# A change to a kernel

A Trainium2 kernel in raw Bass. Each change is traced through the code before it is run; then its result is given, and at the end why.

## The inputs

From the reference program:

~~~python
kernel_name = 'mk_gnn_resnorm_d2_gnn_r32_2d070c'
~~~

The reference program's inputs, by name, type and shape:

~~~text
x: float32 [3125, 64]
src: int32 [53125]
dst: int32 [53125]
edge_attr_3: float32 [53125, 3]
edge_attr_64: float32 [53125, 64]
L0_gnn_W: float32 [8, 64, 64]
L0_gnn_root: float32 [64, 64]
L0_gnn_gamma: float32 [64]
L0_gnn_beta: float32 [64]
L1_gnn_W1: float32 [64, 128]
L1_gnn_b1: float32 [128]
L1_gnn_W2: float32 [128, 64]
L1_gnn_b2: float32 [64]
L1_gnn_bn_gamma: float32 [64]
L1_gnn_bn_beta: float32 [64]
~~~

## The kernel

This version passes the check below. Parts that the changes do not touch are left out, as marked.

~~~python
from contextlib import ExitStack
import concourse.bass as bass
from concourse import mybir
F32 = mybir.dt.float32
I32 = mybir.dt.int32
U8 = mybir.dt.uint8
F8 = mybir.dt.float8e4
BF16 = mybir.dt.bfloat16
ALU = mybir.AluOpType
ACT = mybir.ActivationFunctionType
AX = mybir.AxisListType
def gnn_two_layers(nc, x, src, dst, ea3, ea64, wk_d, root_d, gamma0, beta0,
                   w1_d, b1_d, w2_d, b2_d, gamma1, beta1, out):
    P = 128
    N, C = x.shape
    E = src.shape[0]
    NK = wk_d.shape[0]
    HID = w1_d.shape[1]
    D = ea3.shape[1]
    SLOTS = 4
    CH = 8
    T = -(-E // (P * CH * SLOTS)) * CH * SLOTS
    NCH = T // CH
    AHEAD = SLOTS
    GATHERED = CH * 16
    WIN = 12
    KIN = NK + 1
    ZW = KIN * WIN
    RW = CH * WIN
    NR = -(-(N + WIN) // RW)
    NPAD = NR * RW
    PN = 125
    NT = N // PN
# ... lines 34 to 40 left out
    PAIRS = NT * WIN
    NA = -(-(N + WIN) // 4) * 4
    MB = 3
# ... lines 44 to 50 stand in the diff
    EPS = 1e-5
    assert N == PN * NT and NB <= 4 and BLK == 4 and D == 3 and NK == 8 and NAB == 7
    assert 0 <= LASTROWS < TB and P == 2 * C and HID == P and FULL == T - 1
    ctx = ExitStack()
    with ctx:
        def sb(name, shape, dt=F32):
            return ctx.enter_context(nc.sbuf_tensor(name, shape, dt))
        def sem(name):
            return ctx.enter_context(nc.semaphore(name))
        adj = sb("adj", [P, NT, NA], U8)
        src_col = sb("src_col", [P, T + AHEAD * CH], I32)
        idx = sb("idx", [P, SLOTS, CH], I32)
        dst_col = sb("dst_col", [P, T])
        rel = sb("rel", [P, T + CH])
        comb = sb("comb", [P, T + CH])
        srcp = sb("srcp", [P, T + CH])
# ... lines 67 to 73 stand in the diff
                 BLK * P, BLK * P, N]
        ends = [sum(sizes[:n + 1]) for n in range(len(sizes))]
        lead = NT * NA // 4 - ends[-1]
# ... lines 77 to 86 left out
        whot = sb("whot", [P, 2, CH, ZW])
        ohp = sb("ohp", [P, 2, CH, PN], BF16)
        pair = sb("pair", [P, 2, CH, PAIRS], BF16)
        rows = sb("rows", [P, SLOTS, CH, P])
        z_sb = sb("z_sb", [P, CH, KIN, WIN])
        agg = sb("agg", [P, 2, NPAD])
# ... lines 93 to 97 left out
        ident = sb("ident", [P, P])
        ones = sb("ones", [P, P])
# ... lines 100 to 109 left out
        sq = whot[0:PN, :, :, :].rearrange("p s t w -> p (s t w)")[:, 0:NT * C].rearrange("p (t c) -> p t c", c=C)
# ... lines 111 to 114 left out
        mean = sb("mean", [PN, C])
        var = sb("var", [PN, C])
        std = sb("std", [PN, C])
        scale = sb("scale", [PN, C])
        ln_sum = sb("ln_sum", [PN, NT])
        ln_mean = sb("ln_mean", [PN, NT])
# ... lines 121 to 130 stand in the diff
        fb_whot = rows[:, 1, :, :].rearrange("p t c -> p (t c)")[:, 0:CH * ZW].rearrange(
            "p (t k w) -> p t k w", k=KIN, w=WIN)
        table = basis[0:PN, :, :].rearrange("p t k -> p (t k)").bitcast(BF16)[:, 0:NT * SPLIT * C].rearrange(
            "p (t c) -> p t c", c=SPLIT * C)
        x1_dram = nc.dram_tensor("x1_scratch", (N, C), F32).ap()
        ps = ctx.enter_context(nc.psum_tensor("ps", [P, 8, 512], F32))
        z_ps, t_ps, m_ps = ps[:, 0:2, :], ps[:, 2:4, :], ps[:, 4:4 + MB, :]
        iota_ps = ps[:, 7, 0:PAIRS]
        hot_ps = ps[:, 7, 304:304 + RW]
        pads_set = sem("pads_set")
# ... lines 141 to 146 stand in the diff
        src_col_ready, dst_col_ready, basis_in = sem("src_col_ready"), sem("dst_col_ready"), sem("basis_in")
        base_ready = sem("base_ready")
        base_spread, missed_ready, missed_summed, flag_ready = (
            sem("base_spread"), sem("missed_ready"), sem("missed_summed"), sem("flag_ready"))
        over_ready, over_summed, over_flag_ready = sem("over_ready"), sem("over_summed"), sem("over_flag_ready")
        xt_turned, xt_ready, xroot_done, xroot_ready = (
            sem("xt_turned"), sem("xt_ready"), sem("xroot_done"), sem("xroot_ready"))
        idx_ready = sem("idx_ready")
        begun = sem("begun")
        gathered = [sem(f"gathered{s}") for s in range(SLOTS)]
        ea_loaded = [sem(f"ea_loaded{s}") for s in range(SLOTS)]
# ... lines 158 to 165 stand in the diff
        fb_idx_ready = [sem("fb0_idx_ready"), sem("fb1_idx_ready")]
        fb_w, fb_t = [sem("fb0_w"), sem("fb1_w")], [sem("fb0_t"), sem("fb1_t")]
        fb_step, fb_added = [sem("fb0_step"), sem("fb1_step")], [sem("fb0_added"), sem("fb1_added")]
# ... lines 169 to 185 left out
        table_ready, adj_summed = sem("table_ready"), sem("adj_summed")
# ... lines 187 to 197 left out
        def _(sp):
            sp.wait_ge(pads_set, 3)
            def load_rows(tile, d, loaded, per):
                lead = (BLK - 1) * P * P
                view = d if per == 1 else d.rearrange("e d -> (e d)")
# ... lines 203 to 215 left out
            sp.dma_start(w1[C:P, :], w1_d).then_inc(weights_loaded, 16)
            sp.dma_start(w2[:, :], w2_d).then_inc(weights_loaded, 16)
            sp.dma_start(b1[:, :], b1_d.rearrange("(p a) -> p a", a=1)).then_inc(weights_loaded, 16)
# ... lines 219 to 221 left out
            def load_ea(c, s):
                sp.wait_ge(z_done, c * 2 + 2)
                sp.dma_start(rows[:, s, :, C:P], ea64_full[:, bass.ds(c * CH, CH), :]).then_inc(ea_loaded[s], 16)
# ... lines 225 to 227 left out
            for s in range(SLOTS - 1):
                load_ea(NCH - SLOTS + s, s)
            sp.wait_ge(z_done, NCH * 2)
            sp.dma_start(rows[0:REST, SLOTS - 1, CH - 1, C:P], ea64[FULL * P:E, :]).then_inc(ea_rest_loaded, 16)
            sp.wait_ge(ea_rest_loaded, 16)
# ... lines 233 to 239 stand in the diff
                    sp.wait_ge(fb_added[0], t * NR + 1)
                    sp.dma_start(rows[:, 0, 0, C:P], ea64[bass.ds(t * P, P), :]).then_inc(fb_ea, 16)
                sp.wait_ge(fb_added[0], FULL * NR + 1)
                sp.dma_start(rows[0:REST, 0, 0, C:P], ea64[FULL * P:E, :]).then_inc(fb_ea, 16)
            for b in range(NB):
                ts = bank_tiles(b)
                sp.wait_ge(out_ready, b + 1)
                sp.dma_start(node_major(out)[:, ts[0]:ts[-1] + 1, :],
                             res[:, ts[0]:ts[-1] + 1, :]).then_inc(out_stored, 16)
            sp.wait_ge(out_stored, 16 * NB)
        @block.gpsimd
        def _(pool):
            nc.gpsimd.memset(ident[:, :], 0.0).then_inc(pool_step, 1)
            nc.gpsimd.iota(iota_i[:, :], pattern=[[1, PAIRS]], base=0, channel_multiplier=0).then_inc(iota_ready, 1)
# ... lines 254 to 259 stand in the diff
                    pool.wait_ge(idx_ready, c + 1)
                    pool.wait_ge(z_done, c * 2 + 2)
                    pool.sem_inc(begun, 1)
                    for t in range(CH):
                        pool.indirect_dma_start(
                            rows[:, s, t, 0:C], None, x,
                            bass.IndirectOffsetOnAxis(ap=idx[:, s, t:t + 1], axis=0)).then_inc(gathered[s], 16)
            def gather_again(of, layer):
                with pool.Fori(0, T) as t:
                    pool.wait_ge(fb_idx_ready[layer], t + 1)
                    pool.wait_ge(fb_added[layer], t * NR + 1)
                    pool.sem_inc(begun, 1)
                    pool.indirect_dma_start(
# ... lines 273 to 284 stand in the diff
        @block.tensor
        def _(pe):
            pe.wait_ge(ident_ready, 1)
# ... lines 288 to 316 left out
            pe.wait_ge(xt_ready, -(-NT // 4))
            pe.wait_ge(basis_in, 1)
            pe.wait_ge(weights_loaded, 96)
            for b in range(NB):
                for j in bank_tiles(b):
                    last = nc.tensor.matmul(ps[0:PN, b, (j % TPB) * C:(j % TPB + 1) * C],
                                            xt[:, j * PN:(j + 1) * PN], root[:, :], start=True, stop=True)
# ... lines 324 to 368 stand in the diff
                    with pe.Fori(0, NR) as r:
                        n = t * NR + r
                        pe.wait_ge(fb_fetched[0], t * 16 + 16)
                        pe.wait_ge(fb_ea, t * 16 + 16)
                        pe.wait_ge(fb_w[0], n + 1)
                        for half in range(2):
                            last = nc.tensor.matmul(
                                z_ps[:, half, 0:CH // 2 * ZW], rows[:, 0, 0, :],
                                fb_whot[:, half * (CH // 2):(half + 1) * (CH // 2), :, :].rearrange(
# ... lines 378 to 397 stand in the diff
                        pe.wait_ge(wait[layer], b + 1)
                        last = nc.tensor.matmul(ps[0:PN, 6 + n, 0:C], ones[0:PN, 0:PN], bank_sums[:, n, b, :],
# ... lines 400 to 416 stand in the diff
                return ps[low:low + C, b, 0:min(AB, N - b * AB)]
            for tb in range(NB):
                pe.wait_ge(table_ready, tb + 1)
                for j in bank_tiles(tb):
# ... lines 421 to 431 stand in the diff
                n = min(AB, N - b * AB)
                pe.wait_ge(u_act_ready, b + 1)
                pe.wait_ge(u_dve_ready, b + 1)
# ... lines 435 to 438 left out
            for b in range(NB):
                for j in bank_tiles(b):
                    pe.wait_ge(hid_ready, j // 4 + 1)
                    last = nc.tensor.matmul(ps[0:PN, 1 + b, (j % TPB) * C:(j % TPB + 1) * C],
                                            hid[:, j * PN:(j + 1) * PN], w2[:, :], start=True, stop=True)
                last.then_inc(h1_ps_ready, 1)
            batch_sums(1)
# ... lines 446 to 452 stand in the diff
            for g in range(-(-NT // 4)):
                act.wait_ge(xt_turned, g + 1)
                n = min(4, NT - 4 * g) * PN
                nc.scalar.copy(xt[:, 4 * g * PN:4 * g * PN + n], t_ps[0:C, g % 2, 0:n]).then_inc(xt_ready, 1)
            act.wait_ge(xroot_done, 1)
            for b in range(NB):
                ts = bank_tiles(b)
                last = nc.scalar.copy(xroot[:, ts[0]:ts[-1] + 1, :],
# ... lines 461 to 495 stand in the diff
                    nc.scalar.copy(fb_idx[:, 0:1], src_col[:, bass.ds(t, 1)]).then_inc(fb_idx_ready[layer], 1)
                    if layer == 0:
                        with act.Fori(0, NR) as r:
                            n = t * NR + r
                            act.wait_ge(fb_z, n + 1)
                            for half in range(2):
                                m = CH // 2
                                last = nc.scalar.copy(
# ... lines 504 to 510 stand in the diff
            def batch_and_layer_norm(layer):
                for b in range(NB):
                    ts = bank_tiles(b)
# ... lines 514 to 517 left out
                nc.scalar.activation(std[:, :], var[:, :], ACT.Sqrt).then_inc(std_ready[layer], 1)
                if layer == 0:
                    for b in range(NB):
                        ts = bank_tiles(b)
# ... lines 522 to 524 left out
                for b in range(NB):
                    ts = bank_tiles(b)
                    act.wait_ge(ln_centred[layer], b + 1)
                    nc.scalar.activation(sq[:, ts[0]:ts[-1] + 1, :], h[:, ts[0]:ts[-1] + 1, :],
                                         ACT.Square).then_inc(ln_squared[layer], 1)
                act.wait_ge(ln_var_ready[layer], 1)
# ... lines 531 to 545 stand in the diff
                act.wait_ge(hid_ps_ready, b + 1)
                nc.scalar.activation(hid[:, b * AB:b * AB + n], ps[:, (7, 0)[b % 2], 0:n], ACT.Relu,
                                     bias=b1[:, 0:1]).then_inc(hid_ready, 1)
            batch_and_layer_norm(1)
        @block.vector
        def _(dve):
            steps = [0]
            def then_wait(instruction):
                steps[0] += 1
                instruction.then_inc(dve_step, 1)
                dve.wait_ge(dve_step, steps[0])
            nc.vector.memset(src_rows[0:TB, BLK - 1, :], 0).then_inc(pads_set, 1)
# ... lines 558 to 566 stand in the diff
            nc.vector.tensor_copy(src_rows_f[0:TB, BLK - 1, :], src_rows[0:TB, BLK - 1, :]).then_inc(src_f_ready, 1)
            dve.wait_ge(dst_loaded, 48)
# ... lines 569 to 571 left out
            nc.vector.tensor_copy(src_col[:, T:T + AHEAD * CH], ps[:, 4, 0:AHEAD * CH])
            nc.vector.tensor_copy(srcf[:, :], ps[:, 4, 0:T])
# ... lines 574 to 580 stand in the diff
            nc.vector.memset(comb[:, T:T + CH], -1.0)
            nc.vector.memset(srcp[:, T:T + CH], 0.0)
            nc.vector.memset(rel[:, T:T + CH], -1.0)
            dve.wait_ge(src_col_ready, 1)
            then_wait(nc.vector.tensor_scalar(srcj[:, :], srcf[:, :], 1.0 / PN, -0.496, ALU.mult, ALU.add))
            then_wait(nc.vector.tensor_scalar(srcj[:, :], srcj[:, :], MAGIC, -MAGIC, ALU.add, ALU.add))
# ... lines 587 to 591 left out
            then_wait(nc.vector.tensor_tensor(rel[:, 0:T], dst_col[:, :], ps[:, 6, 0:T], ALU.subtract))
            then_wait(nc.vector.scalar_tensor_tensor(out=comb[:, 0:T], in0=srcj[:, :], scalar=float(WIN),
                                                     in1=rel[:, 0:T], op0=ALU.mult, op1=ALU.add))
            then_wait(nc.vector.tensor_scalar(real[:, :], dst_col[:, :], 0.0, None, ALU.is_ge))
# ... lines 596 to 614 left out
            then_wait(nc.vector.tensor_scalar(w_lohi[:, :, :, 0], w_lohi[:, :, :, 1], -1.0, 1.0, ALU.mult, ALU.add))
# ... lines 616 to 618 left out
            then_wait(last)
# ... lines 620 to 622 left out
            then_wait(last)
            dve.wait_ge(iota_ready, 1)
            nc.vector.tensor_copy(iota_f[:, :], iota_i[:, 0:RW])
            then_wait(nc.vector.tensor_copy(iota_ps, iota_i[:, :]))
            def each(v, n):
# ... lines 628 to 693 stand in the diff
                with dve.Fori(0, NR) as r:
                    n = t * NR + r
                    dve.wait_ge(fb_step[layer], n + t + 1)
                    one_hot = nc.vector.tensor_scalar(fb_hot[:, :], iota_f[:, :], fb_rel[:, 0:1], None, ALU.is_equal)
                    one_hot.then_inc(fb_step[layer], 1)
                    dve.wait_ge(fb_step[layer], n + t + 2)
                    if layer == 0:
                        for w in range(CH):
                            last = nc.vector.tensor_tensor(
                                fb_whot[:, w, :, :],
                                fb_hot[:, w * WIN:(w + 1) * WIN].rearrange("p (a n) -> p a n", a=1
                                                                           ).to_broadcast([P, KIN, WIN]),
                                basis[:, bass.ds(t, 1), :].rearrange("p a k -> p k a").to_broadcast([P, KIN, WIN]),
                                ALU.mult)
                        last.then_inc(fb_w[0], 1)
                    else:
                        dve.sem_inc(fb_w[1], 1)
                    nc.vector.tensor_scalar(fb_rel[:, 0:1], fb_rel[:, 0:1], float(-RW), None, ALU.add)
                    dve.wait_ge(fb_t[layer], n + 1)
# ... lines 713 to 719 stand in the diff
                dve.wait_ge(fb_added[0], 1)
                with dve.Fori(0, T) as t:
# ... lines 722 to 728 stand in the diff
            def spread(v, b):
                return v.rearrange("p (a c) -> p a c", a=1).to_broadcast([PN, len(bank_tiles(b)), C])
            def per_node(v, b):
                ts = bank_tiles(b)
                return v[:, ts[0]:ts[-1] + 1].rearrange("p (t a) -> p t a", a=1).to_broadcast([PN, len(ts), C])
            def sum_tiles(of, n, b, done):
                nc.vector.tensor_reduce(bank_sums[:, n, b, :], tiles_of(of, b).rearrange("p t c -> p c t"),
                                        AX.X, ALU.add).then_inc(done, 1)
            def batch_norm(layer, gamma, beta):
                dve.wait_ge(sums_ready[layer], 1)
                then_wait(nc.vector.tensor_scalar(mean[:, :], ps[0:PN, 6, 0:C], 1.0 / N, None, ALU.mult))
# ... lines 740 to 762 left out
            def layer_norm(layer, to, ready):
                for b in range(NB):
                    ts = bank_tiles(b)
# ... lines 766 to 771 left out
                for b in range(NB):
                    ts = bank_tiles(b)
# ... lines 774 to 779 left out
                then_wait(nc.vector.reciprocal(ln_rstd[:, :], ln_std[:, :]))
                dve.wait_ge(ln_centred[layer], NB)
                for b in range(NB):
                    nc.vector.tensor_tensor(tiles_of(to, b), tiles_of(h, b), per_node(ln_rstd, b),
                                            ALU.mult).then_inc(ready, 1)
            for b in range(NB):
                ts = bank_tiles(b)
# ... lines 787 to 790 left out
                then_wait(nc.vector.tensor_scalar(inv, turned[:, :, C], 1.0, None, ALU.max))
                then_wait(nc.vector.reciprocal(inv, inv))
                then_wait(nc.vector.tensor_tensor(tiles_of(h, b), turned[:, :, 0:C], per_node(inv_cnt, b), ALU.mult))
                nc.vector.tensor_tensor(tiles_of(h, b), tiles_of(h, b), tiles_of(xroot, b), ALU.add
# ... lines 795 to 802 stand in the diff
                last = nc.vector.scalar_tensor_tensor(out=tiles_of(x1, b), in0=tiles_of(h, b), scalar=0.0,
                                                      in1=tiles_of(x_nm, b), op0=ALU.max, op1=ALU.add)
            then_wait(last)
# ... lines 806 to 809 left out
            then_wait(last)
            layer_norm(0, x1, x1_ready)
            dve.wait_ge(x1_ready, NB)
            for b in range(NB):
                for part in range(SPLIT):
                    left = x1 if part == 0 else sq
                    kept = tiles_of(table, b)[:, :, part * C:(part + 1) * C]
                    if part < SPLIT - 1:
                        then_wait(nc.vector.tensor_copy(kept, tiles_of(left, b)))
# ... lines 819 to 836 stand in the diff
                dve.wait_ge(h1_ps_ready, b + 1)
                nc.vector.tensor_tensor(tiles_of(h, b),
                                        ps[0:PN, 1 + b, 0:len(ts) * C].rearrange("p (t c) -> p t c", c=C),
                                        spread(vecs[:, 2, :], b), ALU.add).then_inc(h_ready[1], 1)
# ... lines 841 to 845 left out
            then_wait(last)
# ... lines 847 to 849 left out
def kernel(**inputs):
# ... lines 851 to 855 left out
    for name in _INS:
        a = np.ascontiguousarray(inputs[name])
        arrays[f"in_{name}"] = a
        args.append(nc.dram_tensor(f"in_{name}", a.shape, mybir.dt.from_np(a.dtype), kind="ExternalInput").ap())
# ... lines 860 to 863 left out
~~~

## The check

Each version is built for the chip and then run in the instruction-level simulator with its race detector on. The run must end, and the outputs must be finite and agree with the reference within bounds. A version can fail by a data race, a semaphore race, a deadlock, NaN or inf, wrong values, a read of memory that it has not written, or a refusal by the build. The simulator fills memory that was never written with NaN and refuses most reads of bytes that still belong to an earlier tile.

## Change 1, to the kernel above

~~~diff
--- before.py
+++ after.py
@@ -44,7 +44,7 @@
     AB = 4 * PN
     NAB = -(-N // AB)
     SPLIT = 3
-    COUNT_MAX = 7.0
+    HIGH_BITS = -0x0F0F0F10
     COUNT_SCALE = 512.0
     NOWHERE = -8192.0
     MAGIC = 12582912.0
@@ -67,7 +67,7 @@
         missed_row = sb("missed_row", [P, 1])
         missed_any = sb("missed_any", [1, 2], I32)
         base_f = sb("base_f", [1, T + 1])
-        base = sb("base", [1, CH + T], I32)
+        base = sb("base", [1, T], I32)
         basis = sb("basis", [P, T + CH, KIN])
         place = adj[:, :, :].rearrange("p t w -> p (t w)").bitcast(F32)
         sizes = [BLK * P * D, BLK * P, BLK * P, D * T * 2, T * 4, T, T, T, T, T, T,
@@ -121,10 +121,11 @@
         ln_var = sb("ln_var", [PN, NT])
         ln_std = sb("ln_std", [PN, NT])
         ln_rstd = sb("ln_rstd", [PN, NT])
-        over = sb("over", [PN, T])
+        shared = sb("shared", [PN, 2, NT], BF16)
+        ident_h = sb("ident_h", [PN, PN], BF16)
+        over = sb("over", [PN, NT], I32)
+        over_f = sb("over_f", [PN, NT])
         over_row = sb("over_row", [PN, 1])
-        over_junk = sb("over_junk", [PN, PAIRS], BF16)
-        minus_max = sb("minus_max", [P, 1])
         fb_idx = sb("fb_idx", [P, 1], I32)
         fb_rel = sb("fb_rel", [P, 2])
         fb_hot = sb("fb_hot", [P, RW])
@@ -141,6 +142,7 @@
         src_loaded, dst_loaded, ea3_loaded = sem("src_loaded"), sem("dst_loaded"), sem("ea3_loaded")
         x_loaded, weights_loaded, vecs_loaded = sem("x_loaded"), sem("weights_loaded"), sem("vecs_loaded")
         pool_step = sem("pool_step")
+        ident_h_ready = sem("ident_h_ready")
         ident_ready, iota_ready, ones_ready = sem("ident_ready"), sem("iota_ready"), sem("ones_ready")
         src_f_ready, dst_f_ready = sem("src_f_ready"), sem("dst_f_ready")
         src_turned, dst_turned, ea3_turned = sem("src_turned"), sem("dst_turned"), sem("ea3_turned")
@@ -158,8 +160,8 @@
         ea_rest_loaded = sem("ea_rest_loaded")
         hot_ready, whot_ready, oh_ready = sem("hot_ready"), sem("whot_ready"), sem("oh_ready")
         z_done, zsb_ready = sem("z_done"), sem("zsb_ready")
-        t_ready, t_free, added = sem("t_ready"), sem("t_free"), sem("added")
-        m_ready, m_copied, m_free = sem("m_ready"), sem("m_copied"), sem("m_free")
+        t_ready, t_zeroed, added = sem("t_ready"), sem("t_zeroed"), sem("added")
+        m_ready, shared_ready = sem("m_ready"), sem("shared_ready")
         agg_done, adj_kept = sem("agg_done"), sem("adj_kept")
         fb_ea, fb_z, fb_zsb, fb_done = sem("fb_ea"), sem("fb_z"), sem("fb_zsb"), sem("fb_done")
         fb_fetched = [sem("fb0_fetched"), sem("fb1_fetched")]
@@ -233,7 +235,7 @@
             sp.dma_start(rows[:, SLOTS - 1, 0:CH - 1, C:P], ea64_full[:, FULL - CH + 1:FULL, :]).then_inc(
                 ea_loaded[SLOTS - 1], 16)
             sp.wait_ge(flag_ready, 1)
-            flag = sp.value_load(missed_any[0:1, 0:1], min_val=0, max_val=1 << 24)
+            flag = sp.value_load(missed_any[0:1, 0:1], min_val=0, max_val=1 << 30)
             with sp.If(flag > 0):
                 sp.wait_ge(agg_done, 1)
                 with sp.Fori(0, FULL) as t:
@@ -254,6 +256,8 @@
             pool.wait_ge(pool_step, 1)
             nc.gpsimd.affine_select(out=ident[:, :], in_=ident[:, :], compare_op=ALU.not_equal, fill=1.0,
                                     base=0, pattern=[[-1, P]], channel_multiplier=1).then_inc(ident_ready, 1)
+            pool.wait_ge(ident_ready, 1)
+            nc.gpsimd.tensor_copy(ident_h[:, :], ident[0:PN, 0:PN]).then_inc(ident_h_ready, 1)
             with pool.Fori(0, NCH // SLOTS) as i:
                 for s in range(SLOTS):
                     c = i * SLOTS + s
@@ -273,12 +277,12 @@
                         rows[:, 0, 0, 0:C], None, of,
                         bass.IndirectOffsetOnAxis(ap=fb_idx[:, 0:1], axis=0)).then_inc(fb_fetched[layer], 16)
             pool.wait_ge(flag_ready, 1)
-            flag = pool.value_load(missed_any[0:1, 0:1], min_val=0, max_val=1 << 24)
+            flag = pool.value_load(missed_any[0:1, 0:1], min_val=0, max_val=1 << 30)
             with pool.If(flag > 0):
                 pool.wait_ge(agg_done, 1)
                 gather_again(x, 0)
             pool.wait_ge(over_flag_ready, 1)
-            flag1 = pool.value_load(missed_any[0:1, 1:2], min_val=0, max_val=1 << 24)
+            flag1 = pool.value_load(missed_any[0:1, 1:2], min_val=0, max_val=1 << 30)
             with pool.If(flag1 > 0):
                 pool.wait_ge(x1_stored, 16)
                 gather_again(x1_dram, 1)
@@ -324,45 +328,60 @@
             last.then_inc(xroot_done, 1)
             pe.wait_ge(xroot_ready, 1)
             pe.wait_ge(flag_ready, 1)
-            def count_pairs(c, par, t):
-                pe.wait_ge(oh_ready, c * (CH // 2) + (t // 2 + 1))
-                pe.wait_ge(m_free, c * CH + (t + 1 if t >= MB else (2, 3, 1)[t]))
-                nc.tensor.matmul(m_ps[0:PN, t % MB, 0:PAIRS], ohp[:, par, t, :], pair[:, par, t, :],
-                                 start=True, stop=True).then_inc(m_ready, 1)
-            def through_kernels(ts, hot_of, z_of, ready):
-                nc.tensor.matmul(t_ps[:, ts, RW:2 * RW], ones[:, :], hot_of[:, :, NK * WIN:ZW],
-                                 start=True, stop=True)
-                nc.tensor.matmul(t_ps[C:P, ts, 0:RW], ident[C:P, C:P], z_of[C:P, :, NK, :],
+            def count_pairs(g):
+                c, t = g // CH, g % CH
+                pe.wait_ge(oh_ready, c * 2 + t // (CH // 2) + 1)
+                if g >= MB:
+                    pe.wait_ge(adj_kept, g - MB + 1)
+                last = nc.tensor.matmul(m_ps[0:PN, g % MB, 0:PAIRS], ohp[:, c % 2, t, :], pair[:, c % 2, t, :],
+                                        start=True, stop=True)
+                if g == 0:
+                    last.then_inc(m_ready, 1)
+            def add_shared(g):
+                pe.wait_ge(shared_ready, g)
+                nc.tensor.matmul(m_ps[0:PN, g % MB, 0:PAIRS].rearrange("p (j w) -> p j w", w=WIN)[:, :, 0],
+                                 ident_h[:, :], shared[:, (g - 1) % 2, :], start=False, stop=True,
+                                 skip_group_check=True).then_inc(m_ready, 1)
+            def through_kernels(ts, z_of, ready):
+                nc.tensor.matmul(t_ps[0:C, ts, RW:2 * RW], ident[C:P, C:P], z_of[C:P, :, NK, :],
                                  start=True, stop=True)
                 for k in range(NK):
                     last = nc.tensor.matmul(t_ps[0:C, ts, 0:RW], wk[:, k, :], z_of[0:C, :, k, :],
                                             start=(k == 0), stop=(k == NK - 1))
                 last.then_inc(ready, 1)
-            count_pairs(0, 0, 0)
-            count_pairs(0, 0, 1)
-            with pe.Fori(0, NCH // SLOTS) as i:
-                for s in range(SLOTS):
-                    c = i * SLOTS + s
-                    pe.wait_ge(gathered[s], i * GATHERED + GATHERED)
-                    pe.wait_ge(ea_loaded[s], i * 16 + 16)
-                    pe.wait_ge(whot_ready, c + 1)
-                    for t in range(CH):
-                        half = t // (CH // 2)
-                        if t >= 2:
-                            count_pairs(c, s % 2, t)
-                        if t % (CH // 2) == 0:
-                            pe.wait_ge(zsb_ready, c * 2 + (half + 1))
-                        at = (t % (CH // 2)) * ZW
-                        last = nc.tensor.matmul(z_ps[:, half, at:at + ZW], rows[:, s, t, :], whot[:, s % 2, t, :],
-                                                start=True, stop=True)
-                        if t % (CH // 2) == CH // 2 - 1:
-                            last.then_inc(z_done, 1)
-                    count_pairs(c + 1, (s + 1) % 2, 0)
-                    count_pairs(c + 1, (s + 1) % 2, 1)
-                    pe.wait_ge(zsb_ready, c * 2 + 4)
-                    pe.wait_ge(t_free, c + 1)
-                    through_kernels(s % 2, whot[:, s % 2, :, :], z_sb, t_ready)
-            flag = pe.value_load(missed_any[0:1, 0:1], min_val=0, max_val=1 << 24)
+            def count_edges(ts, hot_of):
+                return nc.tensor.matmul(t_ps[C:P, ts, 0:RW], ones[:, 0:C], hot_of[:, :, NK * WIN:ZW],
+                                        start=True, stop=True)
+            pe.wait_ge(ident_h_ready, 1)
+            pe.wait_ge(t_zeroed, 1)
+            count_pairs(0)
+            for c in range(NCH):
+                s = c % SLOTS
+                pe.wait_ge(gathered[s], (c // SLOTS + 1) * GATHERED)
+                pe.wait_ge(ea_loaded[s], (c // SLOTS + 1) * 16)
+                pe.wait_ge(whot_ready, c + 1)
+                for t in range(CH):
+                    g = c * CH + t
+                    half = t // (CH // 2)
+                    if g + 1 < T and (t > 0 or c == 0):
+                        count_pairs(g + 1)
+                    if t % (CH // 2) == 0 and c > 0:
+                        pe.wait_ge(zsb_ready, (c - 1) * 2 + half + 1)
+                    at = (t % (CH // 2)) * ZW
+                    last = nc.tensor.matmul(z_ps[:, half, at:at + ZW], rows[:, s, t, :], whot[:, c % 2, t, :],
+                                            start=True, stop=True)
+                    if t % (CH // 2) == CH // 2 - 1:
+                        last.then_inc(z_done, 1)
+                    if g + 1 < T:
+                        add_shared(g + 1)
+                if c + 1 < NCH:
+                    count_pairs((c + 1) * CH + 1)
+                if c >= 2:
+                    pe.wait_ge(added, (c - 1) * CH)
+                count_edges(c % 2, whot[:, c % 2, :, :])
+                pe.wait_ge(zsb_ready, c * 2 + 2)
+                through_kernels(c % 2, z_sb, t_ready)
+            flag = pe.value_load(missed_any[0:1, 0:1], min_val=0, max_val=1 << 30)
             with pe.If(flag > 0):
                 pe.wait_ge(agg_done, 1)
                 with pe.Fori(0, T) as t:
@@ -378,20 +397,15 @@
                                     "p w k n -> p (w k n)"), start=True, stop=True)
                         last.then_inc(fb_z, 1)
                         pe.wait_ge(fb_zsb, n + 1)
-                        through_kernels(0, fb_whot[:, :, :, :].rearrange("p w k n -> p w (k n)"), z_sb, fb_t[0])
+                        count_edges(0, fb_whot[:, :, :, :].rearrange("p w k n -> p w (k n)"))
+                        through_kernels(0, z_sb, fb_t[0])
             pe.wait_ge(agg_done, 2)
             for b in range(NB):
                 for j in bank_tiles(b):
                     at = (j % TPB) * (C + 1)
-                    nc.tensor.matmul(ps[0:PN, b, at + C:at + C + 1], agg[0:1, 1, j * PN:(j + 1) * PN],
-                                     ones[0:1, 0:1], start=True, stop=True)
-                    last = nc.tensor.transpose(ps[0:PN, b, at:at + C],
-                                               agg[0:C, 0, j * PN:(j + 1) * PN], ident[0:C, 0:C])
+                    last = nc.tensor.transpose(ps[0:PN, b, at:at + C + 1],
+                                               agg[0:C + 1, 0, j * PN:(j + 1) * PN], ident[0:C + 1, 0:C + 1])
                 last.then_inc(turned0, 1)
-            pe.wait_ge(over_ready, 1)
-            nc.tensor.matmul(ps[0:1, 5, 0:1], missed_row[:, 0:1], ones[:, 0:1], start=True, stop=False)
-            nc.tensor.matmul(ps[0:1, 5, 0:1], over_row[:, 0:1], ones[0:PN, 0:1],
-                             start=False, stop=True).then_inc(over_summed, 1)
             def batch_sums(layer):
                 for n, (wait, ready) in enumerate(((h_summed, sums_ready), (sq_summed, vars_ready))):
                     for b in range(NB):
@@ -400,17 +414,6 @@
                                                 start=(b == 0), stop=(b == NB - 1))
                     last.then_inc(ready[layer], 1)
             batch_sums(0)
-            pe.wait_ge(over_flag_ready, 1)
-            flag1 = pe.value_load(missed_any[0:1, 1:2], min_val=0, max_val=1 << 24)
-            with pe.If(flag1 > 0):
-                with pe.Fori(0, T) as t:
-                    with pe.Fori(0, NR) as r:
-                        n = t * NR + r
-                        pe.wait_ge(fb_fetched[1], t * 16 + 16)
-                        pe.wait_ge(fb_w[1], n + 1)
-                        nc.tensor.matmul(t_ps[C:P, 0, 0:RW], rows[:, 0, 0, 0:C], fb_hot[:, :],
-                                         start=True, stop=True).then_inc(fb_t[1], 1)
-                pe.wait_ge(fb_done, 1)
             def adj_part(b, j):
                 return adj8[0:PN, j, b * AB:min((b + 1) * AB, N)]
             def sum_part(b, low):
@@ -421,11 +424,25 @@
                     for b in range(NAB):
                         nc.tensor.matmul(ps[:, b, 0:min(AB, N - b * AB)], table[:, j, 0:P], adj_part(b, j),
                                          start=(j == 0), stop=False, skip_group_check=True)
+            pe.wait_ge(over_ready, 1)
+            nc.tensor.matmul(ps[0:1, 7, 0:1], missed_row[:, 0:1], ones[:, 0:1], start=True, stop=False)
+            nc.tensor.matmul(ps[0:1, 7, 0:1], over_row[:, 0:1], ones[0:PN, 0:1],
+                             start=False, stop=True).then_inc(over_summed, 1)
             for b in range(NAB):
                 for j in range(NT):
                     last = nc.tensor.matmul(sum_part(b, C * (j % 2)), table[:, j, P:P + C], adj_part(b, j),
                                             start=False, stop=(j >= NT - 2), skip_group_check=True)
                 last.then_inc(adj_summed, 1)
+            pe.wait_ge(over_flag_ready, 1)
+            flag1 = pe.value_load(missed_any[0:1, 1:2], min_val=0, max_val=1 << 30)
+            with pe.If(flag1 > 0):
+                with pe.Fori(0, T) as t:
+                    with pe.Fori(0, NR) as r:
+                        n = t * NR + r
+                        pe.wait_ge(fb_fetched[1], t * 16 + 16)
+                        pe.wait_ge(fb_w[1], n + 1)
+                        nc.tensor.matmul(ps[0:C, 7, 0:RW], rows[:, 0, 0, 0:C], fb_hot[:, :],
+                                         start=True, stop=True).then_inc(fb_t[1], 1)
             def hid_bank(b):
                 return (7, 0)[b % 2]
             for b in range(NAB):
@@ -446,7 +463,7 @@
         @block.scalar
         def _(act):
             def lay_out(c, s):
-                nc.scalar.copy(idx[:, s, :], src_col[:, bass.ds(c * CH, CH)]).then_inc(idx_ready, 1)
+                nc.scalar.copy(idx[:, s, :], src_col[:, c * CH:(c + 1) * CH]).then_inc(idx_ready, 1)
             act.wait_ge(src_col_ready, 1)
             for c in range(AHEAD):
                 nc.scalar.copy(idx[:, c, :], src_col[:, c * CH:(c + 1) * CH]).then_inc(idx_ready, 1)
@@ -461,35 +478,36 @@
                                       ps[0:PN, b, 0:len(ts) * C].rearrange("p (t c) -> p t c", c=C))
             last.then_inc(xroot_ready, 1)
             act.wait_ge(flag_ready, 1)
-            def keep_pairs(c, t):
-                at = act.value_load(base[0:1, bass.ds(c * CH + (CH + t), 1)], min_val=0, max_val=N - 1)
-                act.wait_ge(adj_kept, c * CH + (t + 1))
-                act.wait_ge(m_ready, c * CH + (t + 1))
-                counts = m_ps[0:PN, t % MB, 0:PAIRS]
-                nc.scalar.copy(adj[0:PN, :, bass.ds(at + 1, WIN - 1)],
-                               counts.rearrange("p (j w) -> p j w", w=WIN)[:, :, 1:WIN]).then_inc(adj_kept, 1)
-                act.wait_ge(m_copied, c * CH + (t + 1))
-                nc.scalar.activation(over_junk[:, :], counts, ACT.Relu, bias=minus_max[0:PN, 0:1],
-                                     accum_out=over[:, bass.ds(c * CH + t, 1)]).then_inc(m_copied, 1)
+            def keep_pairs(g):
+                start = starts[0]
+                counts = m_ps[0:PN, g % MB, 0:PAIRS]
+                if g + 1 < T:
+                    starts[0] = act.value_load(base[0:1, g + 1:g + 2])
+                act.wait_ge(m_ready, g + 1)
+                if g + 1 < T:
+                    turn = (starts[0] - start) & 15
+                    nc.scalar.copy(shared[:, g % 2, :], m_ps[0:PN, g % MB, bass.ds(turn, NT, WIN)]
+                                   ).then_inc(shared_ready, 1)
+                if g > 0:
+                    act.wait_ge(adj_kept, g)
+                nc.scalar.copy(adj[0:PN, :, bass.ds(start, WIN)],
+                               counts.rearrange("p (j w) -> p j w", w=WIN)).then_inc(adj_kept, 1)
             def keep_z(c, half):
                 act.wait_ge(z_done, c * 2 + (2 * SLOTS + half + 1))
                 n = CH // 2
                 nc.scalar.copy(z_sb[:, half * n:(half + 1) * n, :, :],
                                z_ps[:, half, 0:n * ZW].rearrange("p (w k n) -> p w k n", w=n, k=KIN)
                                ).then_inc(zsb_ready, 1)
-            with act.Fori(0, NCH // SLOTS) as i:
-                for s in range(SLOTS):
-                    c = i * SLOTS + s
-                    keep_pairs(c, 0)
-                    keep_pairs(c, 1)
-                    act.wait_ge(gathered[s], i * GATHERED + GATHERED)
-                    lay_out(c + AHEAD, s)
-                    keep_pairs(c, 2)
-                    keep_pairs(c, 3)
-                    keep_z(c, 0)
-                    for t in range(CH // 2, CH):
-                        keep_pairs(c, t)
-                    keep_z(c, 1)
+            starts = [act.value_load(base[0:1, 0:1])]
+            for c in range(NCH):
+                for t in range(CH // 2):
+                    keep_pairs(c * CH + t)
+                keep_z(c, 0)
+                if c + AHEAD < NCH:
+                    lay_out(c + AHEAD, c % SLOTS)
+                for t in range(CH // 2, CH):
+                    keep_pairs(c * CH + t)
+                keep_z(c, 1)
             def copy_fb_idx(layer):
                 with act.Fori(0, T) as t:
                     act.wait_ge(fb_added[layer], t * NR + 1)
@@ -504,7 +522,7 @@
                                     z_sb[:, half * m:(half + 1) * m, :, :],
                                     z_ps[:, half, 0:m * ZW].rearrange("p (w k n) -> p w k n", w=m, k=KIN))
                             last.then_inc(fb_zsb, 1)
-            flag = act.value_load(missed_any[0:1, 0:1], min_val=0, max_val=1 << 24)
+            flag = act.value_load(missed_any[0:1, 0:1], min_val=0, max_val=1 << 30)
             with act.If(flag > 0):
                 act.wait_ge(agg_done, 1)
                 copy_fb_idx(0)
@@ -531,15 +549,16 @@
                 nc.scalar.activation(ln_std[:, :], ln_var[:, :], ACT.Sqrt).then_inc(ln_std_ready[layer], 1)
             batch_and_layer_norm(0)
             act.wait_ge(over_flag_ready, 1)
-            flag1 = act.value_load(missed_any[0:1, 1:2], min_val=0, max_val=1 << 24)
+            flag1 = act.value_load(missed_any[0:1, 1:2], min_val=0, max_val=1 << 30)
             with act.If(flag1 > 0):
                 act.wait_ge(x1_ready, NB)
                 act.dma_start(node_major(x1_dram), x1[:, :, :]).then_inc(x1_stored, 16)
                 copy_fb_idx(1)
+                act.wait_ge(fb_done, 1)
             for b in range(NAB):
                 n = min(AB, N - b * AB)
                 act.wait_ge(adj_summed, b + 1)
-                nc.scalar.activation(u[0:C, b * AB:b * AB + n], ps[0:C, b, 0:n], ACT.Copy,
+                nc.scalar.activation(u[C:P, b * AB:b * AB + n], ps[C:P, b, 0:n], ACT.Copy,
                                      scale=COUNT_SCALE).then_inc(u_act_ready, 1)
             for b in range(NAB):
                 n = min(AB, N - b * AB)
@@ -558,9 +577,8 @@
             nc.vector.memset(dst_rows[0:TB, BLK - 1, :], int(NOWHERE)).then_inc(pads_set, 1)
             nc.vector.memset(ea3_rows[0:TB, BLK - 1, :, :], 0.0).then_inc(pads_set, 1)
             nc.vector.memset(ones[:, :], 1.0).then_inc(ones_ready, 1)
-            nc.vector.memset(base[0:1, 0:CH], 0)
             nc.vector.memset(base_f[0:1, T:T + 1], float(N))
-            nc.vector.memset(minus_max[:, :], -COUNT_MAX).then_inc(z_done, 2 * SLOTS)
+            nc.vector.memset(fb_rel[:, :], 0.0).then_inc(z_done, 2 * SLOTS)
             nc.vector.memset(agg[:, :, :], 0.0)
             dve.wait_ge(src_loaded, 48)
             nc.vector.tensor_copy(src_rows_f[:, 0:BLK - 1, :], src_rows[:, 0:BLK - 1, :])
@@ -574,7 +592,7 @@
             nc.vector.tensor_copy(src_col[:, 0:T], ps[:, 4, 0:T]).then_inc(src_col_ready, 1)
             dve.wait_ge(dst_turned, 1)
             nc.vector.tensor_copy(base_f[0:1, 0:T], ps[0:1, 5, 0:T]).then_inc(base_ready, 1)
-            nc.vector.tensor_copy(base[0:1, CH:CH + T], ps[0:1, 5, 0:T])
+            nc.vector.tensor_copy(base[0:1, 0:T], ps[0:1, 5, 0:T])
             nc.vector.tensor_copy(dst_col[:, :], ps[:, 5, 0:T]).then_inc(dst_col_ready, 1)
             nc.vector.memset(basis[:, :, NK], 1.0)
             nc.vector.memset(basis[:, T:T + CH, 0:NK], 0.0)
@@ -628,66 +646,68 @@
                 return v.rearrange("p (t a) -> p t a", a=1).to_broadcast([P, v.shape[-1], n])
             def iota_to(n, tiles):
                 return iota_ps[:, 0:n].rearrange("p (a w) -> p a w", a=1).to_broadcast([P, tiles, n])
-            def build_weights(c, par, n, with_wait=True):
+            def build_weights(c):
                 hot = hot_ps.rearrange("p (t w) -> p t w", w=WIN)
-                if with_wait:
-                    dve.wait_ge(whot_ready, n - 1)
-                nc.vector.tensor_tensor(hot, iota_to(WIN, CH), each(rel[:, bass.ds(c * CH, CH)], WIN),
-                                        ALU.is_equal).then_inc(hot_ready, 1)
-                dve.wait_ge(hot_ready, n)
-                if with_wait:
-                    dve.wait_ge(t_ready, n - 1)
+                ts = slice(c * CH, (c + 1) * CH)
+                if c > 0:
+                    dve.wait_ge(whot_ready, c)
+                nc.vector.tensor_tensor(hot, iota_to(WIN, CH), each(rel[:, ts], WIN), ALU.is_equal
+                                        ).then_inc(hot_ready, 1)
+                if c >= 2:
+                    dve.wait_ge(t_ready, c - 1)
+                dve.wait_ge(hot_ready, c + 1)
                 nc.vector.tensor_tensor(
-                    whot[:, par, :, :].rearrange("p t (k w) -> p t k w", k=KIN),
+                    whot[:, c % 2, :, :].rearrange("p t (k w) -> p t k w", k=KIN),
                     hot.rearrange("p t (a w) -> p t a w", a=1).to_broadcast([P, CH, KIN, WIN]),
-                    basis[:, bass.ds(c * CH, CH), :].rearrange("p t (k a) -> p t k a", a=1
-                                                               ).to_broadcast([P, CH, KIN, WIN]),
+                    basis[:, ts, :].rearrange("p t (k a) -> p t k a", a=1).to_broadcast([P, CH, KIN, WIN]),
                     ALU.mult).then_inc(whot_ready, 1)
-            def build_pairs(c, par, q):
-                nc.vector.tensor_tensor(pair[:, par, 2 * q:2 * q + 2, :], iota_to(PAIRS, 2),
-                                        each(comb[:, bass.ds(c * CH + 2 * q, 2)], PAIRS), ALU.is_equal)
-                nc.vector.tensor_tensor(ohp[:, par, 2 * q:2 * q + 2, :], iota_to(PN, 2),
-                                        each(srcp[:, bass.ds(c * CH + 2 * q, 2)], PN), ALU.is_equal
-                                        ).then_inc(oh_ready, 1)
-            def start_of(n):
-                return dve.value_load(base[0:1, bass.ds(n, 1)], min_val=0, max_val=N - 1)
-            def add_window(at, n, bank, t):
+            def build_pairs(c, half):
+                n = CH // 2
+                ts = slice(c * CH + half * n, c * CH + (half + 1) * n)
+                if c >= 2:
+                    dve.wait_ge(m_ready, (c - 2) * CH + (half + 1) * n)
+                nc.vector.tensor_tensor(pair[:, c % 2, half * n:(half + 1) * n, :], iota_to(PAIRS, n),
+                                        each(comb[:, ts], PAIRS), ALU.is_equal)
+            def build_sources(c, half):
+                n = CH // 2
+                ts = slice(c * CH + half * n, c * CH + (half + 1) * n)
+                nc.vector.tensor_tensor(ohp[:, c % 2, half * n:(half + 1) * n, :], iota_to(PN, n),
+                                        each(srcp[:, ts], PN), ALU.is_equal).then_inc(oh_ready, 1)
+            def start_of(g):
+                return dve.value_load(base[0:1, g:g + 1])
+            def add_window(at, g):
+                c, t = g // CH, g % CH
                 view = agg[:, :, bass.ds(at, WIN)]
+                if g > 0:
+                    dve.wait_ge(added, g)
                 nc.vector.tensor_tensor(
-                    view, view, t_ps[:, bank, 0:2 * RW].rearrange("p (a w) -> p a w", a=2)[:, :, t * WIN:(t + 1) * WIN],
+                    view, view, t_ps[:, c % 2, 0:2 * RW].rearrange("p (a w) -> p a w", a=2)[:, :, t * WIN:(t + 1) * WIN],
                     ALU.add).then_inc(added, 1)
-                dve.wait_ge(added, n + 1)
-            def add_shared(at, c, t):
-                view = adj[0:PN, :, bass.ds(at, 1)]
-                dve.wait_ge(m_copied, c * CH + (t + 2))
-                nc.vector.tensor_tensor(
-                    view, view, m_ps[0:PN, t % MB, 0:PAIRS].rearrange("p (j w) -> p j w", w=WIN)[:, :, 0:1],
-                    ALU.add).then_inc(m_free, 1)
-            nc.vector.memset(fb_rel[:, :], 0.0).then_inc(zsb_ready, 2)
-            nc.vector.memset(fb_hot[:, :], 0.0).then_inc(t_free, 1)
-            nc.vector.memset(std[:, :], 0.0).then_inc(m_free, MB)
-            nc.vector.memset(mean[:, :], 0.0).then_inc(m_copied, 1)
+            nc.vector.memset(fb_hot[:, :], 0.0)
             dve.wait_ge(xroot_ready, 1)
-            nc.vector.memset(t_ps[:, 1, :], 0.0).then_inc(t_ready, 1)
-            nc.vector.memset(adj[0:PN, :, 0:1], 0).then_inc(adj_kept, 1)
-            build_weights(0, 0, 1, False)
-            for q in range(CH // 2):
-                build_pairs(0, 0, q)
-            with dve.Fori(0, NCH // SLOTS) as i:
-                for s in range(SLOTS):
-                    c = i * SLOTS + s
-                    build_weights(c + 1, (s + 1) % 2, c + 2)
-                    for q in range(CH // 2):
-                        build_pairs(c + 1, (s + 1) % 2, q)
-                        before = [start_of(c * CH + t) for t in (2 * q, 2 * q + 1)]
-                        now = [start_of(c * CH + (CH + t)) for t in (2 * q, 2 * q + 1)]
-                        for n, t in enumerate((2 * q, 2 * q + 1)):
-                            add_window(before[n], c * CH + t, (s + 1) % 2, t)
-                            add_shared(now[n], c, t)
-                    dve.sem_inc(t_free, 1)
-            dve.wait_ge(t_ready, NCH + 1)
+            nc.vector.memset(t_ps[:, :, :], 0.0).then_inc(t_zeroed, 1)
+            for c in range(NCH + 1):
+                if c < NCH:
+                    build_weights(c)
+                g = (c - 2) * CH
+                for half in range(2):
+                    n = CH // 2
+                    if c < NCH:
+                        build_pairs(c, half)
+                    if c >= 2:
+                        at = [start_of(g + half * n + t) for t in range(n - 1)]
+                    if c < NCH:
+                        build_sources(c, half)
+                    if c >= 2:
+                        at.append(start_of(g + half * n + n - 1))
+                        dve.wait_ge(t_ready, c - 1)
+                        for t in range(n):
+                            add_window(at[t], g + half * n + t)
+            dve.wait_ge(t_ready, NCH)
             for t in range(CH):
-                add_window(start_of(NCH * CH + t), NCH * CH + t, (NCH - 1) % 2, t)
+                g = (NCH - 1) * CH + t
+                add_window(start_of(g), g)
+            dve.wait_ge(added, T)
             dve.sem_inc(agg_done, 1)
             def all_ranges(t, layer, into, of):
                 nc.vector.tensor_copy(fb_rel[:, 0:1], dst_col[:, bass.ds(t, 1)]).then_inc(fb_step[layer], 1)
@@ -713,7 +733,7 @@
                     view = into(r)
                     nc.vector.tensor_tensor(view, view, of, ALU.add).then_inc(fb_added[layer], 1)
                     dve.wait_ge(fb_added[layer], n + 2)
-            flag = dve.value_load(missed_any[0:1, 0:1], min_val=0, max_val=1 << 24)
+            flag = dve.value_load(missed_any[0:1, 0:1], min_val=0, max_val=1 << 30)
             with dve.If(flag > 0):
                 dve.wait_ge(agg_done, 1)
                 nc.vector.memset(agg[:, :, :], 0.0).then_inc(fb_added[0], 1)
@@ -722,7 +742,6 @@
                     all_ranges(t, 0, lambda r: agg[:, :, bass.ds(r * RW, RW)],
                                t_ps[:, 0, 0:2 * RW].rearrange("p (a w) -> p a w", a=2))
             dve.sem_inc(agg_done, 1)
-            nc.vector.reduce_sum(over_row[:, :], over[:, :], axis=AX.X).then_inc(over_ready, 1)
             def tiles_of(a, b):
                 ts = bank_tiles(b)
                 return a[:, ts[0]:ts[-1] + 1, :]
@@ -795,8 +814,6 @@
                                         ).then_inc(h_ready[0], 1)
                 dve.wait_ge(h_ready[0], b + 1)
                 sum_tiles(h, 0, b, h_summed[0])
-            dve.wait_ge(over_summed, 1)
-            nc.vector.tensor_copy(missed_any[0:1, 1:2], ps[0:1, 5, 0:1]).then_inc(over_flag_ready, 1)
             dve.wait_ge(vecs_loaded, 80)
             batch_norm(0, vecs[:, 0, :], vecs[:, 1, :])
             for b in range(NB):
@@ -819,18 +836,26 @@
                         then_wait(nc.vector.tensor_tensor(tiles_of(sq, b), tiles_of(left, b), kept, ALU.subtract))
                     else:
                         nc.vector.tensor_copy(kept, tiles_of(left, b)).then_inc(table_ready, 1)
+            then_wait(nc.vector.tensor_reduce(over[:, :], adj[0:PN, :, :].bitcast(I32), AX.X, ALU.bitwise_or))
+            then_wait(nc.vector.tensor_scalar(over[:, :], over[:, :], HIGH_BITS, None, ALU.bitwise_and))
+            then_wait(nc.vector.tensor_scalar(over_f[:, :], over[:, :], 0.0, None, ALU.not_equal))
+            nc.vector.reduce_sum(over_row[:, :], over_f[:, :], axis=AX.X).then_inc(over_ready, 1)
+            dve.wait_ge(over_summed, 1)
+            nc.vector.tensor_copy(missed_any[0:1, 1:2], ps[0:1, 7, 0:1]).then_inc(over_flag_ready, 1)
             dve.wait_ge(over_flag_ready, 1)
-            flag1 = dve.value_load(missed_any[0:1, 1:2], min_val=0, max_val=1 << 24)
+            flag1 = dve.value_load(missed_any[0:1, 1:2], min_val=0, max_val=1 << 30)
             with dve.If(flag1 > 0):
-                nc.vector.memset(adj[:, :, :].rearrange("p t w -> p (t w)").bitcast(I32), 0).then_inc(fb_added[1], 1)
+                dve.wait_ge(adj_summed, NAB)
+                nc.vector.memset(ps[:, 0:NAB, :], 0.0).then_inc(fb_added[1], 1)
+                dve.wait_ge(fb_added[1], 1)
                 with dve.Fori(0, T) as t:
-                    all_ranges(t, 1, lambda r: agg[C:P, 0, bass.ds(r * RW, RW)], t_ps[C:P, 0, 0:RW])
-                nc.vector.memset(fb_rel[:, :], 0.0).then_inc(fb_done, 1)
+                    all_ranges(t, 1, lambda r: agg[0:C, 1, bass.ds(r * RW, RW)], ps[0:C, 7, 0:RW])
+                dve.sem_inc(fb_done, 1)
             for b in range(NAB):
                 n = min(AB, N - b * AB)
                 dve.wait_ge(adj_summed, b + 1)
-                nc.vector.scalar_tensor_tensor(out=u[C:P, b * AB:b * AB + n], in0=ps[C:P, b, 0:n],
-                                               scalar=COUNT_SCALE, in1=agg[C:P, 0, b * AB:b * AB + n],
+                nc.vector.scalar_tensor_tensor(out=u[0:C, b * AB:b * AB + n], in0=ps[0:C, b, 0:n],
+                                               scalar=COUNT_SCALE, in1=agg[0:C, 1, b * AB:b * AB + n],
                                                op0=ALU.mult, op1=ALU.add).then_inc(u_dve_ready, 1)
             for b in range(NB):
                 ts = bank_tiles(b)
~~~

### Trace

1. Hunks in order.
- `HIGH_BITS` replaces `COUNT_MAX`. `base` loses its CH lead.
- New `shared`, `ident_h`, `over` (I32), `over_f`. `over_junk` and `minus_max` go.
- Semaphores: `t_zeroed`, `shared_ready`, `ident_h_ready` come; `t_free`, `m_copied`, `m_free` go.
- SP and Pool: `max_val` changes; Pool writes `ident_h`.
- PE: the main loop is unrolled. `add_shared` accumulates into banks 4..6, `count_edges` writes `t_ps[C:P]`, and the z residue goes to `t_ps[0:C, ts, RW:2*RW]`. One transpose of C+1 rows. The overflow sum moves to bank 7 and fallback 1 moves after the adjacency sums.
- ACT: `keep_pairs` copies a whole window and a shared column; `lay_out` loses its gather wait; `u` halves swap.
- DVE: loops unrolled, `t_ps` zeroed, `over` computed from `adj`, fallback 1 zeroes banks 0..6.

2. Sizes. `NAB == 7` needs N > 3000, and `iota_ps` of `PAIRS` must end by column 304, so NT = 25, N = 3125, PAIRS = 300, NA = 3140. C = 64, RW = 96, ZW = 108; half a chunk is 432 columns, within a bank.

3. Does the `m_ps` ring hold? `count_pairs(0)` goes to bank 4 and increments `m_ready` to 1. At c=0, t=0, `count_pairs(1)` goes to bank 5, then `add_shared(1)` waits `shared_ready` 1. ACT's `keep_pairs(0)` waits `m_ready` 1 and supplies it. `count_pairs(3)` returns to bank 4 after `adj_kept` 1, the last ACT read of that bank. At the chunk seam t=7 issues pair 8 and the tail issues pair 9; at c=1, t=0 is skipped and t=1 issues 10. The last chunk is cut by `g + 1 < T` and `c + 1 < NCH`. Each pair is issued once, before its `add_shared`.

4. Is `shared` overwritten early? `keep_pairs(g)` writes `shared[g % 2]` after `m_ready` g+1, which is `add_shared(g)`. `add_shared(g-1)`, reader of the same slot, precedes it on PE, where matmuls complete in order. No early overwrite.

5. Does accumulation add? `count_pairs` has `start=True` on the bank; `add_shared` has `start=False` on columns just written. The Trainium skill's PSUM page says a set bit accumulates. Other groups between the two use other banks, so the sum is right.

6. Can PE, ACT and DVE deadlock? Middle trip, c=2. DVE waits `t_ready` 1 (chunk 0 finished), builds the first half, reads chunk 0's windows and adds them. PE's chunk 1 at t=7 needs `oh_ready` 5, chunk 2's first half, which DVE gives before any wait on chunk 1. PE's `count_edges` for c=2 waits `added` 8, made in this DVE trip. ACT's `keep_z(c, 0)` needs z for t=3, and PE before that needs `adj_kept` 8c+2, given by the first four `keep_pairs`. At the end, DVE trip NCH adds chunk NCH-2, then waits `t_ready, NCH`. The chain terminates.

7. Are `pair`, `ohp` and `whot` reused safely? `build_pairs(c, half)` waits `m_ready` at (c-2)*8 + 4 or 8, so the earlier matmuls are finished; `build_sources` follows in the DVE FIFO. `whot` waits `t_ready, c - 1`, after all readers of chunk c-2.

8. `lay_out` without its gather wait: `keep_z(c, 0)` precedes it and waits on PE's z for chunk c, which came after `gathered[s]`. The order is transitive.

9. Who writes `t_ps[C:P, ts, RW:2*RW]`, read by `add_window`? Between the `xroot` matmuls and `add_window`, only the DVE memset, awaited through `t_zeroed`. `start=True` clears bits and not data, so zeros remain, fallback 0 included. `agg[C:P, 0]` gets counts and row C feeds column C of the transpose. `agg[0:C, 1]` gets the residue, used by `u[0:C]`; the halves swap consistently.

10. One concern in `through_kernels`: `ident[C:P, C:P]` contracts over rows 64..127 into partitions 0..63, and `wk` over rows 0..63 follows into the same bank and quadrants. The Trainium skill's PSUM page warns that different row tiles must not write one bank × quadrant together. Previously they hit different quadrants. On silicon this is a hazard; whether the race detector treats two ordered TensorE instructions so is not shown. It stays open.

11. Are the last `adj` copies ordered before readers? PE's explicit waits stop at T-3. `keep_z(NCH-1, 1)` follows the last copy in ACT's FIFO, and its `zsb_ready` gates `t_ready`, then DVE, then `table_ready`. The order exists.

12. `turn = (starts[0] - start) & 15`: an offset up to 11 selects the right column. An offset of 12 would select a neighbour's column, but only if a tile spans all 12 nodes; the coverage test is left out. The largest index, 15 + 24*12 = 303, stays in the bank.

13. The overflow test: -0x0F0F0F10 is 0xF0F0F0F0 in 32 bits and needs 24 significant bits, so an fp32 immediate keeps it. Counts to 15 pass.

14. Does it read bytes nobody wrote? `adj[0:PN, :, :]` includes columns to 3139. Windows start at most at 3124 and end at 3135, so 3136..3139 of every tile hold old `place` scratch, or nothing. The tail word of tile 0 is word 784. The sizes sum to 13365 if T = 416, so `lead` is about 6260 words. The bytes are integers, so a NaN fill only sets high bits and `flag1` becomes nonzero: fallback 1 would run rather than corrupt a value.

15. Is fallback 1 then right? DVE waits `adj_summed, NAB`, zeroes banks 0..6, and adds messages from bank 7 to `agg[0:C, 1]`. ACT waits `fb_done` before reading the banks. PE's `hid` matmuls wait for `u_act_ready` and `u_dve_ready`. Fallback 1 writes bank 7 only after `over_flag_ready`, past the flag read. Results stay right, only slower.

16. Removed waits: PE's `fb_done` is covered by the `u` semaphores. The initial credits on `t_ready`, `zsb_ready`, `adj_kept` and `m_free` went, and the rewritten waits match the new bases. `value_load` without limits depends on the builder.

17. Weighing: the semaphore chains hold and the arithmetic is consistent. The riskiest new access is the whole-row read of `adj` for `over`; its worst printed consequence is closed by the fallback, `dve.wait_ge(adj_summed, NAB)` with `act.wait_ge(fb_done, 1)`. The forecast is a pass, with a refusal of the unwritten tail bytes the chief risk and the row-tile conflict second.

Verdict before the run: it passes the check (chance of passing: 60 in 100).

### Result

The version failed with a data race.

~~~text
PsumBankConflict: PSUM bank conflict (core 0): PE WRITE(ps) and the earlier PE WRITE(ps) both use PSUM bank 2, partitions 0-31, and nothing orders them: the earlier instruction is PE instruction #101 and engine PE is only synchronized with PE instructions through #97. PSUM collision: two Tensor Engine matmuls from different row tiles (stationary operands at SBUF partitions 64 and 0, tiling mode 64x64) write the same PSUM bank quadrant (partitions 0-63 and 0-63) without ordering. The PE array runs different row tiles of one tiling mode concurrently; on trn2 this is NRT error 1004 (PSUM_COLLISION) at 4 or more fp32 columns per matmul and silently wrong sums at 1-2 columns.
Prior Instruction I-562 :  PE Matmult wait:S[zsb_ready]>=2 out=[dt.float32@ps_set+1120:[[4096, 64], [1, 96]]] in=[dt.float32@z_sb_set+55392:[[864, 64], [108, 8], [1, 12]], dt.float32@ident_set+8256:[[128, 64], [1, 64]]] start_tensor_calc=True stop_tensor_calc=True tile_size=(64, 64) tile_position=(64, 0) 
Current Instruction I-563 :  PE Matmult out=[dt.float32@ps_set+1024:[[4096, 64], [1, 96]]] in=[dt.float32@z_sb_set:[[864, 64], [108, 8], [1, 12]], dt.float32@wk_set:[[512, 64], [1, 64]]] start_tensor_calc=True stop_tensor_calc=False tile_size=(64, 64) tile_position=(0, 0) 
~~~

## Trying a fix

Step 10 found it: prior I-562 is the `ident[C:P, C:P]` product from row tile 64, current I-563 the first `wk` product from row tile 0, both into bank 2, partitions 0-63. One edit in `through_kernels` also mends bank 3 and fallback 0.

~~~diff
--- before.py
+++ after.py
@@ -344,5 +344,5 @@
                                  skip_group_check=True).then_inc(m_ready, 1)
             def through_kernels(ts, z_of, ready):
-                nc.tensor.matmul(t_ps[0:C, ts, RW:2 * RW], ident[C:P, C:P], z_of[C:P, :, NK, :],
+                nc.tensor.matmul(t_ps[0:C, ts, RW:2 * RW], ident[:, C:P], z_of[:, :, NK, :],
                                  start=True, stop=True)
                 for k in range(NK):
~~~

The residue product now contracts all 128 rows, so it and `wk` no longer use separate row tiles of one 64x64 mode. Columns C:P of `ident` still select rows 64-127; the other rows add finite values times zero, and `z_sb` is written whole before the wait. The old kernel already put a 128-row product before a 64-row one in one quadrant. Left is the read of the tail bytes of `adj`, which this fault may have hidden. Chance of passing: 68 in 100.

The patched version stopped with an error in the simulator.

~~~text
NotImplementedError: TENSOR_REDUCE takes min, max, add, subtract, mult, abs_max or bitwise_xor, not bitwise_or
~~~

### A second try, on top of the first

The row-tile conflict is gone: the run now reaches the overflow test and stops at a second fault that the first one hid. The change wrote `tensor_reduce(over[:, :], ..., ALU.bitwise_or)`, and TENSOR_REDUCE has no `bitwise_or`. The lines join all bytes of a tile's row, keep the high four bits of each with 0xF0F0F0F0, and ask whether any is set. That is the question whether one unsigned byte is at least 16. `max` is on the message's list, so a maximum over the U8 values of `adj`, compared with 16, supplies the same test. `bitwise_xor` would not: two equal high bits cancel. The byte view also can stop at column N, so the tail bytes N..NA-1, which need not hold a count, are no longer read. `over` and the mask then have no user.

~~~diff
--- before.py
+++ after.py
@@ -45,5 +45,5 @@
     NAB = -(-N // AB)
     SPLIT = 3
-    HIGH_BITS = -0x0F0F0F10
+    COUNT_LIMIT = 16.0
     COUNT_SCALE = 512.0
     NOWHERE = -8192.0
@@ -124,5 +124,4 @@
         shared = sb("shared", [PN, 2, NT], BF16)
         ident_h = sb("ident_h", [PN, PN], BF16)
-        over = sb("over", [PN, NT], I32)
         over_f = sb("over_f", [PN, NT])
         over_row = sb("over_row", [PN, 1])
@@ -837,7 +836,6 @@
                     else:
                         nc.vector.tensor_copy(kept, tiles_of(left, b)).then_inc(table_ready, 1)
-            then_wait(nc.vector.tensor_reduce(over[:, :], adj[0:PN, :, :].bitcast(I32), AX.X, ALU.bitwise_or))
-            then_wait(nc.vector.tensor_scalar(over[:, :], over[:, :], HIGH_BITS, None, ALU.bitwise_and))
-            then_wait(nc.vector.tensor_scalar(over_f[:, :], over[:, :], 0.0, None, ALU.not_equal))
+            then_wait(nc.vector.tensor_reduce(over_f[:, :], adj[0:PN, :, 0:N], AX.X, ALU.max))
+            then_wait(nc.vector.tensor_scalar(over_f[:, :], over_f[:, :], COUNT_LIMIT, None, ALU.is_ge))
             nc.vector.reduce_sum(over_row[:, :], over_f[:, :], axis=AX.X).then_inc(over_ready, 1)
             dve.wait_ge(over_summed, 1)
~~~

The reduction uses a listed operation, and bytes up to 255 are exact in fp32. Each instruction on `over_f` waits for the one before it. Columns 0 to N-1 are the ones that the adjacency matmuls read anyway, so no new byte is touched, and the last ACT copy is ordered earlier through `zsb_ready`. Shapes stay [PN, NT]. What remains is a fault later than this point, in the `adj_summed` part or the moved fallback, which neither run has shown clean. Chance of passing: 80 in 100.

The patched version passed the check.

The patched version passed, so both faults are closed in the check; it was not run on a chip. The patch cures them: both stationary operands now start at partition 0, one over 128 rows and one over 64, so they are no longer two different row tiles of one tiling mode, and the byte maximum asks the same question of columns 0 to N-1. It gives up the word-wise test, four bytes to an element, and reads 3125 elements per tile instead of 785. The result does not show whether either fallback branch ran.

## Why change 1 failed

The deciding rule is on the Trainium skill's PSUM page: different row tiles of one tiling mode must not write one bank × quadrant of PSUM at the same time, and software has to order them. Disjoint columns do not help, and queue order is not enough. Before the change the identity product went to `t_ps[C:P, ts, 0:RW]`, in quadrants that the `wk` matmuls did not touch.

With all 128 rows contracted, rows 0-63 of the columns `ident[:, C:P]` are zero, so the product is unchanged.

A chip would be harmed by the first fault: the PSUM page measured error 1004 at 4 or more columns, and each matmul here writes 96.

The second fault has its own rule, given by the run: a TENSOR_REDUCE takes only the operations on its list, and `bitwise_or` is not one of them. The kernel before the change counted overflows with a ScalarE accumulator and `reduce_sum`, so it never asked for such a reduction.

The trace in hindsight. Step 10 found the exact pair and the rule, then left it open: "whether the race detector treats two ordered TensorE instructions so is not shown". Step 17 then ranked it below the read of `adj`. The unchecked assumption was that two matmuls on one queue may count as ordered. The TensorE page says that matmuls in different row groups run concurrently, starting about 4 ns apart, and the PSUM page gives the collision as measured.

Step 13 checked the mask of the overflow test but not whether `tensor_reduce` accepts `bitwise_or`, which was the second fault. That an fp32 immediate keeps `HIGH_BITS` is right as arithmetic, but it does not settle what a bitwise operation masks with. The Trainium skill's page on VectorE scalar operands says that in raw-bit mode an immediate is a raw 32-bit pattern.

Step 14 saw tail columns 3136 to 3139 of `adj` read without a printed writer, and closed it through the fallback, which does not answer a refused read. The patched version does not read them; no run tested that read alone.

To carry over. When a change moves a matmul's output to other partitions, compare the start partitions of its operands with those of neighbouring matmuls writing the same bank and quadrant. Different row tiles of one tiling mode there need ordering beyond the TensorE queue, even for disjoint columns. When a change gives an instruction a new operation, check that this instruction takes it.
